# A change to a kernel

A Trainium2 kernel in raw Bass. Each change is traced through the code before it is run; then its result is given, and at the end why.

## The inputs

From the reference program:

~~~python
kernel_name = 'mk_metaformer_d4_conv_nhwc128_r4_e77193'
~~~

The reference program's inputs, by name, type and shape:

~~~text
x: float32 [2, 32, 32, 32]
L0_conv_in_proj_w: float32 [128, 32]
L0_conv_conv_w: float32 [64, 1, 3, 3]
L0_conv_conv_b: float32 [64]
L0_conv_x_proj_w: float32 [4, 40, 64]
L0_conv_dt_projs_w: float32 [4, 64, 8]
L0_conv_dt_projs_b: float32 [4, 64]
L0_conv_A_logs: float32 [256, 16]
L0_conv_Ds: float32 [256]
L0_conv_ln_w: float32 [64]
L0_conv_ln_b: float32 [64]
L0_conv_out_proj_w: float32 [32, 64]
L0_ffn_W: float32 [32, 32]
L0_ffn_V: float32 [32, 32]
L0_ffn_gamma: float32 [32]
L0_ffn_beta: float32 [32]
L1_conv_W: float32 [3, 3, 32, 32]
L1_conv_beta: float32 [3]
L1_conv_v: float32 [3]
L1_conv_bias: float32 [3]
L1_ffn_gate_w: float32 [16, 32]
L1_ffn_gate_b: float32 [16]
L1_ffn_weight1: float32 [16, 33, 128]
L1_ffn_weight2: float32 [16, 129, 32]
L2_conv_coefs: float32 [32, 32, 15]
L2_conv_bias: float32 [1, 1, 1, 32]
L2_conv_diag_bias: float32 [1, 1, 1, 32]
L2_ffn_W: float32 [32, 32]
L2_ffn_V: float32 [32, 32]
L2_ffn_gamma: float32 [32]
L2_ffn_beta: float32 [32]
L3_conv_Wq: float32 [32, 32]
L3_conv_Wk: float32 [32, 32]
L3_conv_Wv: float32 [32, 32]
L3_conv_pos1: float32 [1, 1, 2, 64, 64]
L3_conv_pos2: float32 [1, 1, 2, 16, 16]
L3_conv_pos3: float32 [1, 1, 2, 256, 256]
L3_conv_pos4: float32 [1, 1, 2, 4, 4]
L3_conv_Wo: float32 [32, 32]
L3_conv_bo: float32 [32]
L3_ffn_gate_w: float32 [16, 32]
L3_ffn_gate_b: float32 [16]
L3_ffn_weight1: float32 [16, 33, 128]
L3_ffn_weight2: float32 [16, 129, 32]
~~~

## The kernel

This version passes the check below. Parts that the changes do not touch are left out, as marked.

~~~python
import itertools
import numpy as np
import concourse.bass as bass
from concourse import mybir
from contextlib import ExitStack
F32 = mybir.dt.float32
BF16 = mybir.dt.bfloat16
I32 = mybir.dt.int32
ACT = mybir.ActivationFunctionType
ALU = mybir.AluOpType
AX_X = mybir.AxisListType.X
NB, SIDE, C = 2, 32, 32
T = SIDE * SIDE
R = NB * C
# ... lines 15 to 17 left out
NW = (SIDE // WIN) ** 2
POS = WIN * WIN
L = NB * POS
RANK = 8
BANK = 512
# ... lines 23 to 29 left out
class Signals(dict):
    def __init__(self, nc, ctx):
        super().__init__()
        self.nc, self.ctx = nc, ctx
# ... lines 34 to 36 left out
class Chain:
    def __init__(self, eng, sem):
        self.eng, self.sem, self.n = eng, sem, 0
# ... lines 40 to 43 left out
def build_program(nc, io):
    with ExitStack() as ctx:
        sig = Signals(nc, ctx)
        chain_n = {"dve": 0, "act": 0, "pool": 0}
        def sb(name, shape, dt=F32, stack=ctx):
            return stack.enter_context(nc.sbuf_tensor(name, shape, dt))
        def ps(name, shape, dt=F32, stack=ctx):
            return stack.enter_context(nc.psum_tensor(name, shape, dt))
# ... lines 52 to 57 left out
        ident = sb("ident", [128, 128])
        ones64 = sb("ones64", [R, R])
        eps6 = sb("eps6", [128, 1])
        eps5 = sb("eps5", [128, 1])
        x = sb("x", [R, T])
        xn_one = sb("xn_one", [R + 1, T])
        xn = xn_one[0:R]
        xn_tok = sb("xn_tok", [128, T // 128, R])
        ln_sq = sb("ln_sq", [128, 2, 4 * R])
        ln_stat = sb("ln_stat", [128, 2, 4, 4 * NB])
        ln_warm = sb("ln_warm", [128, 1])
        stream = sb("stream", [128, BANK], BF16)
        def keep_streaming(pe, dump, n):
            for _ in range(n):
# ... lines 72 to 86 stand in the diff
                t = (4 * h + j) * 128
                ins = pe.transpose(self.turned[h][:, j * R:(j + 1) * R], x[:, t:t + 128], ident[0:R, 0:R])
                if j == 3:
                    ins.then_inc(sig["ln_turned"], 1)
            def turn_back(self, pe, h, j):
                if j == 0:
                    pe.wait_ge(*self.at("ln_scaled", h))
                ins = pe.transpose(self.back[h][:, j * 128:(j + 1) * 128], xn_tok[:, 4 * h + j], ident[:])
                if j == 3:
                    ins.then_inc(sig["ln_back"], 1)
            def pe(self, pe, fill):
                for move in (self.turn, self.turn_back):
                    for h in range(2):
                        for j in range(4):
                            move(pe, h, j)
                    if move == self.turn:
                        keep_streaming(pe, self.dump, fill)
            def dve(self, dve):
# ... lines 105 to 112 stand in the diff
                    dve.scalar_tensor_tensor(by_token(tok(h)), spread(ln_stat[:, h, 0]), -1.0 / C, by_token(self.turned[h]),
                                             ALU.mult, ALU.add).then_inc(sig["ln_centred"], 1)
                for h in range(2):
                    dve.wait_ge(*self.at("ln_squared", h))
                    dve.tensor_reduce(ln_stat[:, h, 1], by_token(ln_sq[:, h]), AX_X, ALU.add).then_inc(sig["ln_square"], 1)
                for h in range(2):
# ... lines 119 to 122 left out
            def act_roots(self, act, h):
                act.wait_ge(*self.at("ln_square", h))
                act.activation(ln_stat[:, h, 2], ln_stat[:, h, 1], ACT.Sqrt, bias=self.eps[:, 0:1], scale=1.0 / C).then_inc(sig["ln_sd"], 1)
            def act(self, act):
                act.activation(ln_warm[:], self.eps[:], ACT.Sqrt)
# ... lines 128 to 130 left out
                for h in range(2):
                    self.act_roots(act, h)
                for h in range(2):
                    act.wait_ge(*self.at("ln_back", h))
                    act.copy(xn[:, h * BANK:(h + 1) * BANK], self.back[h]).then_inc(sig["ln_out"], 1)
            def wait_out(self, eng, h=1):
# ... lines 137 to 170 stand in the diff
            conv = sb("conv", [128, NW, POS], stack=st)
            w_out = sb("w_out", [128, R], stack=st)
            ln_w = sb("ln_w", [128, 1], stack=st)
            ln_b = sb("ln_b", [128, 1], stack=st)
            skip = sb("skip", [L, 4, D], stack=st)
            tok_skip = sb("tok_skip", [L, NW, D], stack=st)
# ... lines 177 to 184 left out
            above = sb("above", [128, 2, NW * L], stack=st)
# ... lines 186 to 188 left out
            with ExitStack() as s2:
# ... lines 190 to 197 left out
                perm = sb("perm", [L, 4, L], stack=s2)
                padded = sb("padded", [128, SIDE + 2, SIDE + 2], stack=s2)
                acc = sb("acc", [128, SIDE // 2, SIDE], stack=s2)
                pick_f = y_l[0:96, 0:2].rearrange("p k w d -> p (k w d)").rearrange("p (n m) -> p n m", n=NS)
                with ExitStack() as s3:
                    p_a = ps("p_a", [128, T], stack=s3)
# ... lines 204 to 216 stand in the diff
                                         (skip, "skip"), (pick_f, "pick"), (w_out, "w_out"),
                                         (ln_w, "ln_w"), (ln_b, "ln_b"), (unperm, "unperm")):
                                sp.dma_start(t[:] if t is not pick_f else t, io[n]).then_inc(sig["load_scan"], 16)
# ... lines 220 to 241 stand in the diff
                            pe.wait_ge(sig["padded_in"], 2)
                            for wy in range(2):
                                for k in range(9):
                                    last = pe.matmul(p_a[:, wy * BANK:wy * BANK + WIN * SIDE], taps[:, k], tap_rows(k, WIN * wy, WIN), start=(k == 0), stop=(k == 8))
                                last.then_inc(sig["conv_upper"], 1)
# ... lines 247 to 253 stand in the diff
                            for k in range(1, 8):
                                link(dve.scalar_tensor_tensor(acc[:], tap_rows(k, MID, MID), w_conv[:, k:k + 1], acc[:], ALU.mult, ALU.add))
                            dve.scalar_tensor_tensor(acc[:], tap_rows(8, MID, MID), w_conv[:, 8:9], acc[:], ALU.mult, ALU.add).then_inc(sig["conv_lower"], 1)
                            unchain(link, "dve")
# ... lines 258 to 265 stand in the diff
                                               p_v[:, h * BANK:(h + 1) * BANK].rearrange("p (y x) -> p y x", y=16),
                                               ACT.Copy).then_inc(sig["padded_in"], 1)
                            act.wait_ge(sig["load_in"], 64)
                            link(act.activation(decay[:], decay[:], ACT.Exp))
                            link(act.activation(decay[:], decay[:], ACT.Copy, scale=-1.0))
                            act.wait_ge(sig["z"], 1)
                            act.activation(z_gate[:], p_z[:], ACT.Silu)
# ... lines 273 to 275 left out
                            upper = [p_a[:, wy * BANK:wy * BANK + WIN * SIDE].rearrange("p (y x) -> p y x", y=WIN) for wy in range(2)]
# ... lines 277 to 284 left out
                with ExitStack() as s3:
                    p_t = ps("p_t", [L, NW * D], stack=s3)
                    p_w = ps("p_w", [128, 128], stack=s3)
                    p_s = ps("p_s", [128, 4, BANK], stack=s3)
                    NPAIR = NW // 2
                    with nc.Block() as block:
                        @block.gpsimd
                        def _(pool):
                            pool.tensor_copy(pick[:], pick_f)
                            pool.memset(zeros[:], 0.0)
                            pool.tensor_tensor(skip[:, 0:2], skip[:, 0:2], skip[:, 2:4], ALU.add).then_inc(sig["skip_pairs"], 1)
                            pool.wait_ge(sig["skip_pairs"], 1)
                            pool.tensor_tensor(skip[:, 0], skip[:, 0], skip[:, 1], ALU.add).then_inc(sig["skip_pairs"], 1)
                            pool.wait_ge(sig["skip_pairs"], 2)
                            pool.wait_ge(sig["tok_copied"], 2)
                            pool.tensor_tensor(tok_skip[:], tok[:], skip[:, 0:1].broadcast_to([L, NW, D]), ALU.mult)
                        @block.tensor
                        def _(pe):
                            for w in range(NW):
                                for b in range(NB):
                                    rows = slice(b * D, (b + 1) * D)
                                    last = pe.matmul(p_t[b * POS:(b + 1) * POS, w * D:(w + 1) * D], conv[rows, w], ident[rows, rows],
# ... lines 307 to 327 left out
                        def _(dve):
                            for h in range(2):
                                dve.wait_ge(sig["tok_turned"], h + 1)
                                dve.tensor_copy(tok[:, 8 * h:8 * h + 8].rearrange("p w d -> p (w d)"), p_t[:, h * BANK:(h + 1) * BANK]).then_inc(sig["tok_copied"], 1)
                            dve.wait_ge(sig["step_weight"], 1)
                            for back in range(2):
                                rows = slice(back * D, (back + 1) * D)
                                dve.tensor_copy(w_dt[rows, :, back * D:(back + 1) * D],
                                                p_w[rows, :].rearrange("p (k d) -> p k d", k=2))
                            for i in range(0, NPAIR, 2):
                                dve.wait_ge(sig["seq_made"], i + 1)
                                copy_seq(i, dve.tensor_copy).then_inc(sig["seq_copied_even"], 1)
                        @block.scalar
                        def _(act):
                            act.activation(ln_one[:, 0:1], ln_one[:, 0:1], ACT.Ln, bias=1.0)
                            act.activation(ln_one[:, 1:2], ln_one[:, 1:2], ACT.Exp).then_inc(sig["ln_one"], 1)
                            for i in range(1, NPAIR, 2):
                                act.wait_ge(sig["seq_made"], i + 1)
                                copy_seq(i, act.copy).then_inc(sig["seq_copied_odd"], 1)
                with ExitStack() as s3:
                    p_bc = ps("p_bc", [128, 4, BANK], stack=s3)
                    p_d = ps("p_d", [128, 4, BANK], stack=s3)
# ... lines 350 to 358 left out
                    with nc.Block() as block:
                        @block.tensor
                        def _(pe):
                            for i in range(NCH):
                                k, c = cols(i)
                                if i >= 4:
                                    pe.wait_ge(sig["step_read"], i - 3)
                                pe.matmul(p_d[:, i % 4], w_dt[:, k], seqf[:, k, c], start=True, stop=True).then_inc(sig["step_made"], 1)
                                if i < 4:
                                    for kb in range(2):
                                        last = pe.matmul(p_bc[kb * R:(kb + 1) * R, i], w_bc[:, kb], seqf[:, kb, c], start=True, stop=True)
                                    last.then_inc(sig["bc_made"], 1)
                            pe.wait_ge(sig["log1"], 1)
                            keep_streaming(pe, p_d[:, 0], 18)
                        @block.scalar
                        def _(act):
                            act.wait_ge(sig["ln_one"], 1)
                            for i in range(NCH):
# ... lines 377 to 379 left out
                                act.activation(above[:, k, c], p_d[:, i % 4], ACT.Relu, bias=b_dt[:, k:k + 1]).then_inc(sig["step_read"], 1)
# ... lines 381 to 391 left out
                        def _(dve):
                            for i in range(NCH + 1):
# ... lines 394 to 407 left out
                                if i >= 1:
# ... lines 409 to 411 left out
                                    dve.scalar_tensor_tensor(above[:, k, c], above[:, k, c], ln_one[:, 0:1], drive[:, k, c],
# ... lines 413 to 419 left out
                            dve.tensor_tensor(step[:, k, c], step[:, k, c], above[:, k, c], ALU.add).then_inc(sig["softplus"], 1)
# ... lines 421 to 423 left out
                        def _(sp):
                            for i, s in enumerate(("part_hi", "part_mid", "part_lo")):
                                sp.wait_ge(sig[s], 4)
                                for k in range(2):
                                    for dst, row in ((b_parts, 0), (c_parts, 32)):
                                        sp.dma_start(dst[32 * i:32 * i + 32, k], part[i][k * R + row:k * R + row + 32]).then_inc(sig["parts_stacked"], 16)
                            sp.wait_ge(sig["parts_stacked"], 192)
            with ExitStack() as s2:
# ... lines 432 to 434 left out
                p_bb = ps("p_bb", [128, 2, UC], stack=s2)
                p_cb = ps("p_cb", [128, UC], stack=s2)
                p_y = ps("p_y", [L, HW8, 128], stack=s2)
# ... lines 438 to 469 left out
                with nc.Block() as block:
                    @block.tensor
                    def _(pe):
                        def sum_states(v, w, n):
                            for j in range(w, w + n):
                                last = pe.matmul(p_y[:, j], hc[:, v % RING, j * L:(j + 1) * L], ident[:],
                                                 start=False, stop=(v % NS == NS - 1 and j % 4 == 3))
                            return last
                        def clear_sums():
                            for w in (0, 4):
                                pe.matmul(p_y[:, w:w + 4].rearrange("p w d -> p (w d)"), zeros[:], stream[:], start=True, stop=False)
                        def in_order(dst, w, n, orders, first, skips, last):
                            out = dst.rearrange("p w d -> p (w d)")
                            if skips:
                                pe.matmul(out, ident[:], tok_skip[:, w:w + n].rearrange("p w d -> p (w d)"), start=first, stop=False)
                            for i, k in enumerate(orders):
                                ins = pe.matmul(out, unperm[:, k], y_l[:, k, w:w + n].rearrange("p w d -> p (w d)"),
                                                start=(first and not skips and i == 0), stop=(last and i == len(orders) - 1))
                            return ins
                        for u in range(NU + RING):
                            if u < NU:
# ... lines 491 to 504 left out
                                if u < RING:
                                    keep_streaming(pe, p_y[:, 0:4].rearrange("p w d -> p (w d)"), 4)
# ... lines 507 to 537 left out
                        for h in range(2):
                            pe.wait_ge(sig["y_normed"], h + 1)
                            for w in range(HW8 * h, HW8 * (h + 1)):
                                for b in range(NB):
                                    rows = slice(b * POS, (b + 1) * POS)
                                    last = pe.matmul(p_img[b * D:(b + 1) * D, w * POS:(w + 1) * POS], y_tok[rows, w], ident[rows, rows], start=True, stop=True)
                            last.then_inc(sig["y_turned"], 1)
                            if h == 0:
                                keep_streaming(pe, p_y[:, 0:4].rearrange("p w d -> p (w d)"), 5)
                        for h in range(2):
# ... lines 548 to 550 left out
                            keep_streaming(pe, p_y[:, 0:4].rearrange("p w d -> p (w d)"), (2, 4)[h])
                    @block.scalar
                    def _(act):
# ... lines 554 to 589 left out
                        act.activation(ln_warm[:], eps5[:], ACT.Sqrt)
# ... lines 591 to 594 left out
                        def roots(h):
                            w = slice(HW8 * h, HW8 * (h + 1))
                            act.wait_ge(sig["y_sqsum"], h + 1)
                            act.activation(stat[:, 2, w], stat[:, 1, w], ACT.Sqrt, bias=eps5[:, 0:1], scale=1.0 / D).then_inc(sig["y_sd"], 1)
# ... lines 599 to 664 left out
                    def _(pool):
                        pool.memset(d_a[:].rearrange("p u (w l) -> p (u w) l", l=L)[:, :, 0:1], 0.0).then_inc(sig["first_decay_zero"], 1)
                        for u in range(NU):
                            if u in (0, 2 + NS, 2 + 2 * NS):
                                k, c0, _ = unit(NS * (u // NS + 1))
                                c = slice(c0, c0 + UC)
                                pool.tensor_tensor(step[:, k, c], step[:, k, c], above[:, k, c], ALU.add).then_inc(sig["softplus"], 1)
# ... lines 672 to 685 left out
        more(nc, io, locals())
def more(nc, io, loc):
    ctx, sig, sb, ps, chain, unchain, Norm = (loc[k] for k in ("ctx", "sig", "sb", "ps", "chain", "unchain", "Norm"))
    keep_streaming, stream = loc["keep_streaming"], loc["stream"]
    x, xn, ident, eps5, eps6, ones64, xn_tok = (loc[k] for k in ("x", "xn", "ident", "eps5", "eps6", "ones64", "xn_tok"))
    xn_one = loc["xn_one"]
# ... lines 692 to 694 left out
    def recurrent(tag, swept, use, beside):
        per_use = {"load": 48}
        s = lambda name: sig["rec_" + name] if name not in ("state", "preact") else sig[tag + name]
        at = lambda name, n: (s(name), use * per_use.get(name, 1) + n)
        with ExitStack() as st:
# ... lines 700 to 707 left out
            with ExitStack() as s2:
                p_a = ps(tag + "p_a", [128, T], stack=s2)
                p_b = ps(tag + "p_b", [128, T], stack=s2)
                p_w = ps(tag + "p_w", [128, NB, BANK], stack=s2)
                quarter = lambda b, h: slice((2 * b + h) * C, (2 * b + h + 1) * C)
                both = lambda b: slice(2 * b * C, 2 * (b + 1) * C)
                norm = Norm(p_a, p_b, eps5)
                with nc.Block() as block:
                    @block.sync
                    def _(sp):
                        for t, src in ((w, io[tag + "_W"]), (v, io[tag + "_V"]), (gb, io[tag + "_gb"])):
                            sp.dma_start(t[:], src).then_inc(s("load"), 16)
                        beside.load(sp)
                        sp.wait_ge(*at("load", 48))
                    @block.tensor
                    def _(pe):
                        norm.pe(pe, 11)
                        pe.wait_ge(*at("load", 48))
                        if swept:
                            beside.pe_sum(pe, p_a)
                        norm.wait_out(pe, 1)
# ... lines 729 to 733 left out
                        if swept:
                            beside.pe_square_sum(pe, p_a)
                            keep_streaming(pe, norm.dump, 18)
                            pe.wait_ge(*at("shift", 1))
                            keep_streaming(pe, norm.dump, 5)
                        else:
                            keep_streaming(pe, p_a[:, 0:BANK], 11)
                            pe.wait_ge(*at("shift", 1))
                            keep_streaming(pe, p_a[:, 0:BANK], 4)
                    @block.vector
                    def _(dve):
                        link = chain(dve, "dve")
                        norm.dve(dve)
                        if swept:
                            beside.dve_spread(dve, link, p_a)
# ... lines 749 to 764 left out
                    def _(act):
                        norm.act(act)
                        act.wait_ge(*at("stats", 1))
                        act.activation(mv[hi, 4:5], mv[hi, 1:2], ACT.Sqrt, bias=eps5[hi, 0:1]).then_inc(s("sd"), 1)
                        if swept:
                            beside.act_root(act, p_a)
                        act.wait_ge(*at("shift", 1))
                        for h, c in halves():
                            act.activation(by_batch[hi, c, 0], p_w[quarter(0, h), 0], ACT.Identity, bias=mv[hi, 6:7], scale=mv[hi, 5:6])
                    @block.gpsimd
                    def _(pool):
                        pool.memset(yx[0:C, 0:NB * T], 0.0)
            with ExitStack() as s2:
                p_z = ps(tag + "p_z", [128, 2, BANK], stack=s2)
                if not swept:
                    HALF, BULK = T // 2, T - 128
                    FILL, STEP, WINDOW, LEAST = 512, 473, 3413, 3290
                    p_step = p_z[0:C, 0].rearrange("p (n b) -> p n b", b=NB)
                    front = beside(s2, by_batch)
                    with nc.Block() as block:
                        @block.tensor
                        def _(pe):
                            def fill(columns):
                                parts = (columns + BANK - 1) // BANK
                                each = columns // parts // 16 * 16
                                for _ in range(parts):
                                    pe.matmul(p_z[:, 1, 0:each], stream[:, 0:128], stream[:, 0:each], start=True, stop=True)
# ... lines 792 to 823 left out
                            assert not columns and next(others, None) is None
                        @block.scalar
                        def _(act):
                            for t in range(T):
                                act.wait_ge(s("preact"), t + 1)
                                act.activation(yx[0:C, NB * (t + 1):NB * (t + 2)], p_step[:, t % 2], ACT.Sigmoid).then_inc(s("state"), 1)
                        @block.vector
                        def _(dve):
                            dve.wait_ge(s("state"), HALF)
                            front.add_states(dve, 0)
                            front.dve(dve)
                            dve.wait_ge(s("state"), BULK)
                            front.add_states(dve, 1)
                            front.dve_bulk(dve)
                        @block.gpsimd
                        def _(pool):
                            front.pool(pool)
                    front.rest(p_z)
                else:
                    p_f = ps(tag + "p_f", [C, BANK], stack=s2)
                    p_g = ps(tag + "p_g", [R, BANK], stack=s2)
                    p_fill = ps(tag + "p_fill", [128, BANK], stack=s2)
                    SEG = 16
                    NSEG = T // SEG
# ... lines 848 to 855 left out
                    def flock(i, f, at):
                        total = NSEG - SWEEPS + 1 + i // SEG
                        first, end = (0, NSEG // 2) if f == 0 else (NSEG // 2, total)
                        return end - first, slice(SEG * first + at, SEG * (end - 1) + at + 1, SEG)
                    with nc.Block() as block:
                        @block.tensor
                        def _(pe):
                            for i in range(SWEEPS * SEG):
                                if i == 2 * SEG - 4:
                                    beside.pe_gram(pe, p_g)
                                for f in range(2):
# ... lines 867 to 869 left out
                                    pe.matmul(p_z[0:C, f, 0:NB * n], v[:, 0:C], by_batch[:, cols], start=True, stop=True).then_inc(s("preact"), 1)
                                if i == 0:
                                    keep_streaming(pe, p_fill[:], 4)
                                else:
                                    pe.matmul(p_fill[:, 0:BESIDE], stream[:, 0:128], stream[:, 0:BESIDE], start=True, stop=True)
                            keep_streaming(pe, p_fill[:], 3)
                            pe.wait_ge(s("differ"), 1)
                            pe.matmul(p_f[:, 0:1], ones64[0:C, 0:C], count[:], start=True, stop=True).then_inc(s("differs"), 1)
                            keep_streaming(pe, p_fill[:], 2)
                            pe.wait_ge(s("flag"), 1)
                            again = pe.value_load(flag[0:1, 0:1], min_val=0, max_val=1)
                            with pe.If(again != 0):
                                with pe.Fori(0, T, UNROLL) as t0:
                                    for u in range(UNROLL):
                                        pe.wait_ge(s("state_again"), t0 + u + 1)
                                        pe.matmul(p_z[:, u % 2, 0:NB], v[:], yx[:, bass.ds(NB * t0 + NB * u, NB)], start=True, stop=True).then_inc(s("preact_again"), 1)
                        @block.scalar
                        def _(act):
                            for i in range(SWEEPS * SEG):
                                for f in range(2):
# ... lines 890 to 893 left out
                                    act.activation(by_batch[0:C, cols], p_z[0:C, f, 0:NB * n].rearrange("p (n b) -> p n b", b=NB), ACT.Sigmoid).then_inc(s("state"), 1)
# ... lines 895 to 898 left out
                            with act.If(again != 0):
                                with act.Fori(0, T, UNROLL) as t0:
                                    for u in range(UNROLL):
                                        act.wait_ge(s("preact_again"), t0 + u + 1)
                                        act.activation(yx[0:C, bass.ds(NB * t0 + NB * (u + 1), NB)], p_z[0:C, u % 2, 0:NB], ACT.Sigmoid).then_inc(s("state_again"), 1)
# ... lines 904 to 920 left out
            p_moving = ps(tag + "p_moving", [128, BANK], stack=st)
            with nc.Block() as block:
                @block.tensor
                def _(pe):
                    keep_streaming(pe, p_moving[:], 11)
                @block.vector
                def _(dve):
                    dve.tensor_tensor(x[0:C], x[0:C], by_batch[0:C, 1:T + 1, 0], ALU.add)
                    dve.wait_ge(*at("moved", 1))
                    dve.tensor_tensor(x[C:R], x[C:R], xn[C:R], ALU.add)
                @block.scalar
                def _(act):
                    act.activation(xn[C:R], by_batch[0:C, 1:T + 1, 1], ACT.Copy).then_inc(s("moved"), 1)
    with ExitStack() as st:
# ... lines 935 to 950 left out
        class Filter:
            def load(self, sp):
                sp.dma_start(wf[:], io["bin_w"]).then_inc(sig["load_bin"], 16)
                sp.dma_start(sc[:], io["bin_s"]).then_inc(sig["load_bin"], 16)
            def pe_sum(self, pe, p):
                pe.wait_ge(sig["w_sum"], 1)
                pe.matmul(p[0:R, BANK - 1:BANK], ones64[:], sm[:, 0:1], start=True, stop=True).then_inc(sig["w_total"], 1)
            def pe_square_sum(self, pe, p):
                pe.wait_ge(sig["w_sqsum"], 1)
                pe.matmul(p[0:R, T - 1:T], ones64[:], sm[:, 2:3], start=True, stop=True).then_inc(sig["w_sqtotal"], 1)
# ... lines 961 to 973 left out
            def pe_gram(self, pe, p):
                pe.wait_ge(sig["gram_rows"], 1)
                pe.matmul(p[:, 0:30], ones64[:], gram[:].rearrange("p a b -> p (a b)"), start=True, stop=True).then_inc(sig["gram"], 1)
# ... lines 977 to 1018 left out
        p_a = ps("b1p_a", [128, T], stack=st)
        p_b = ps("b1p_b", [128, T], stack=st)
        p_c = ps("b1p_c", [128, 2, BANK], stack=st)
        PART = BANK // 2
        norm = Norm(p_a, p_b, eps6)
# ... lines 1024 to 1026 left out
        with nc.Block() as block:
            @block.gpsimd
            def _(pool):
                pool.memset(pad1[:], 0.0).then_inc(sig["bin_zero"], 1)
            @block.tensor
            def _(pe):
                norm.pe(pe, 11)
                norm.wait_out(pe)
                keep_streaming(pe, norm.dump, 28)
                pe.wait_ge(sig["acts"], 1)
                pe.wait_ge(sig["acts_further"], 1)
                for n in range(2):
                    for k in range(NPAIRS):
                        for h in range(2):
                            y0 = 16 * h + 8 * n + k % K1
                            x0 = 0 if k < K1 else 2
                            last = pe.matmul(p_c[h * R:(h + 1) * R, n, 0:PART], wc[:, k], pad1[:, y0:y0 + 8, x0:x0 + SIDE],
                                             start=(k == 0), stop=(k == NPAIRS - 1))
                    last.then_inc(sig["bin_conv"], 1)
            @block.scalar
            def _(act):
                norm.act(act)
                for n in range(NACT):
                    act.wait_ge(sig["act_in"], n + 1)
                    act.activation(sg[:, n], sg[:, n], ACT.Sign).then_inc(sig["act_sign"], 1)
                act.wait_ge(sig["acts"], 1)
                act.copy(further, inner).then_inc(sig["acts_further"], 1)
            @block.vector
            def _(dve):
                link = chain(dve, "dve")
                norm.dve(dve)
                norm.wait_out(dve)
# ... lines 1059 to 1076 left out
    def experts(tag, use):
        per_use = {"load": 96, "logits": 4, "weights": 2, "w_turned": 2, "w_tok": 2, "pool_read": 2, "spread": 2}
        s = lambda name: sig["moe_" + name]
        at = lambda name, n: (s(name), use * per_use.get(name, 1) + n)
        G = NB * E
        NTG = T // 128
        with ExitStack() as st:
# ... lines 1084 to 1102 left out
            p_a = ps(tag + "p_a", [128, T], stack=st)
            p_b = ps(tag + "p_b", [128, T], stack=st)
            p_l2 = ps(tag + "p_l", [128, 2, BANK], stack=st)
            p_t = ps(tag + "p_t", [128, 2, BANK], stack=st)
            norm = Norm(p_a, p_b, eps5)
            p_l = p_l2[0:G].rearrange("p h n -> p (h n)")
            p_m = p_a[0:G]
            p_pool, p_e, p_r = p_a[0:R, 0:G], p_b[0:C, BANK:BANK + G], p_a[0:G, BANK:BANK + C]
            p_x = [p_l2[h * R:(h + 1) * R, h] for h in range(2)]
            PER = NTG // 2
            with nc.Block() as block:
                @block.sync
                def _(sp):
                    for t, n in ((gate, tag + "_gate"), (w1, tag + "_w1"), (w2, tag + "_w2"), (b2, tag + "_b2"), (own, "own")):
                        sp.dma_start(t[:], io[n]).then_inc(s("load"), 16)
                    sp.dma_start(pooled[3 * C:], io["own_one"]).then_inc(s("load"), 16)
                    sp.wait_ge(*at("load", 96))
                @block.gpsimd
                def _(pool):
                    pool.memset(pooled[0:3 * C], 0.0).then_inc(s("zeros"), 1)
                @block.tensor
                def _(pe):
                    fill = lambda n: keep_streaming(pe, norm.dump, n)
                    norm.pe(pe, 11)
                    pe.wait_ge(*at("load", 96))
                    for h, c in halves():
                        norm.wait_out(pe, h)
                        for dst in (p_l, p_m):
                            pe.matmul(dst[:, c], gate[:], xn_one[:, c], start=True, stop=True).then_inc(s("logits"), 1)
# ... lines 1132 to 1156 left out
                    pe.transpose(p_r, outs[:].rearrange("p b e -> p (b e)"), ident[0:C, 0:C]).then_inc(s("out_turned"), 1)
                    fill(2)
                    pe.wait_ge(*at("outb", 1))
                    for h, c in halves():
                        pe.matmul(p_x[h], outb[:].rearrange("p b c -> p (b c)"), wt[:, c], start=True, stop=True).then_inc(s("spread"), 1)
# ... lines 1162 to 1168 left out
                def _(act):
                    norm.act(act)
                    act.activation(warm[:, 0:1], eps5[:], ACT.Exp)
                    act.wait_ge(*at("logits", 4))
                    act.wait_ge(*at("neg_max", 1))
                    act.activation(pr[:], p_m, ACT.Exp, bias=small[:, 0:1], accum_out=small[:, 1:2]).then_inc(s("exp"), 1)
                    act.activation(warm[:, 1:2], eps5[:], ACT.Gelu)
                    act.wait_ge(*at("pooled", 1))
                    act.wait_ge(*at("zeros", 1))
                    take_pooled(1, act.copy)
                    act.wait_ge(*at("hidden", 1))
                    act.activation(hid[:], p_t[:, 0, 0:G], ACT.Gelu).then_inc(s("gelu"), 1)
                @block.vector
                def _(dve):
                    link = chain(dve, "dve")
                    norm.dve(dve)
# ... lines 1185 to 1194 left out
                    dve.tensor_scalar(shares[:], ident[0:G, 0:G], small[:, 2:3], None, ALU.mult).then_inc(s("weights"), 1)
# ... lines 1196 to 1210 left out
                    for h, c in halves():
                        dve.wait_ge(*at("spread", h + 1))
                        dve.tensor_tensor(x[:, c], x[:, c], p_x[h], ALU.add)
                    unchain(link, "dve")
    experts("L1", 0)
    with ExitStack() as st:
# ... lines 1217 to 1225 left out
        p_a = ps("e2p_a", [128, T], stack=st)
        p_b = ps("e2p_b", [128, T], stack=st)
        p_c = ps("e2p_c", [128, 2, BANK], stack=st)
        p_r = ps("e2p_r", [128, 2, BANK], stack=st)
        norm = Norm(p_a, p_b, eps6)
        xi = xn[:].rearrange("p (i j) -> p i j", j=SIDE)
        with nc.Block() as block:
            @block.sync
            def _(sp):
                sp.dma_start(ew[:], io["eq_w"]).then_inc(sig["load_eq"], 16)
                sp.dma_start(eb[:], io["eq_b"]).then_inc(sig["load_eq"], 16)
                sp.wait_ge(sig["load_eq"], 32)
            @block.tensor
            def _(pe):
                norm.pe(pe, 6)
                pe.wait_ge(sig["load_eq"], 32)
                norm.wait_out(pe)
                turned = xn[:].rearrange("p (i j) -> p j i", j=SIDE)
# ... lines 1244 to 1246 left out
                for h in range(2):
                    last = pe.matmul(half(h)[0], ew[:, 10], turned[:, 16 * h:16 * h + 16], start=False, stop=True)
# ... lines 1249 to 1263 left out
                keep_streaming(pe, norm.dump, 17)
            @block.scalar
            def _(act):
                norm.act(act)
            @block.vector
            def _(dve):
                link = chain(dve, "dve")
                norm.dve(dve)
                norm.wait_out(dve)
# ... lines 1273 to 1295 left out
    with ExitStack() as st:
# ... lines 1297 to 1407 left out
        class Front:
            @staticmethod
            def load(sp):
                loads = [(aq, "at_q"), (ak, "at_k"), (av, "at_v"), (ae1, "at_e1"), (ae3, "at_e3"), (pos1, "pos1"), (pos2, "pos2"),
                         (pos3, "pos3"), (pos4, "pos4"), (abo, "at_bo"), (ao, "at_o"), (aow, "at_ow"), (centre, "centre"), (spread_var, "spread_var")]
                for t, n in loads:
                    sp.dma_start(t if n in ("at_v", "at_e3") else t[:], io[n]).then_inc(sig["load_at"], 16)
            def __init__(self, stack, by_batch):
                self.by_batch = by_batch
                self.p_tok, self.p_back = ps("atp_tok", [128, BANK], stack=stack), ps("atp_back", [128, BANK], stack=stack)
                self.p_q, self.p_e = ps("atp_q", [128, 2, BANK], stack=stack), ps("atp_e", [128, 2, BANK], stack=stack)
                self.early_banks = [self.p_q[:, 0], self.p_q[:, 1], self.p_e[:, 0], self.p_e[:, 1]]
                self.turn_banks = [self.p_tok[:], self.p_back[:]]
# ... lines 1421 to 1430 left out
            def turn(self, pe, part):
                a, b = self.PARTS[part]
                together = 2 if (b - a) % 2 == 0 else 3
                for t in range(a, b):
# ... lines 1435 to 1438 left out
                    ins = pe.transpose(self.p_tok[:, t * R:(t + 1) * R], x[:, t * 128:(t + 1) * 128], ident[0:R, 0:R])
                    if t == b - 1:
                        ins.then_inc(sig["part_turned"], 1)
            def turn_back(self, pe, part):
                a, b = self.PARTS[part]
                for t in range(a, b):
                    if (t - a) % 2 == 0:
                        yield 540, 2 * 128 * min(2, b - t)
                    if t == a:
                        pe.wait_ge(sig["part_scaled"], part + 1)
                    ins = pe.transpose(self.p_back[:, t % 4 * 128:(t % 4 + 1) * 128], xn_two[:, t - a], ident[:])
                    if t == b - 1:
                        ins.then_inc(sig["part_back"], 1)
            def norm(self, dve, link, part):
# ... lines 1453 to 1455 left out
                turned = by_token(self.p_tok[:, a * R:b * R])
# ... lines 1457 to 1462 left out
                link(dve.tensor_reduce(total, turned, AX_X, ALU.add))
                link(dve.scalar_tensor_tensor(tok, spread(total), -1.0 / C, turned, ALU.mult, ALU.add))
# ... lines 1465 to 1483 left out
            def centre_old(self, pe):
                pe.wait_ge(sig["weights_in"], 2 * EARLY)
                pe.matmul(self.p_tok[:, 0:128], centre[:, 0], x[:, T - 128:T], start=True, stop=False).then_inc(sig["last_centred"], 1)
# ... lines 1487 to 1490 left out
            def sum_squares(self, pe):
                pe.wait_ge(sig["squared"], 1)
                pe.matmul(self.p_back[:, 0:128], spread_var[:], by_chan[:, 1], start=True, stop=True).then_inc(sig["last_centred"], 1)
# ... lines 1494 to 1507 left out
            def project(self, pe, part, g, dst, order):
                a, b = self.PARTS[part]
                first = True
                for r, n, src in strips(g, xo[:, WITHIN[g]], 4 * a, 4 * (b - a)):
                    out = dst[:, r * SIDE:(r + n) * SIDE].rearrange("p (v y x) -> p v y x", y=n, x=8 if g == 0 else 16)
                    for y in range(0, n, 4):
                        yield 570, 4 * 128
                        if first:
                            pe.wait_ge(sig["xo_made"], order)
                            first = False
# ... lines 1518 to 1705 left out
            def rest(self, p_z):
                p_tok, p_back, p_q, p_e = self.p_tok, self.p_back, self.p_q, self.p_e
                p_t, p_o = p_z, p_e[:, 1]
                p_x = [p_e[h * R:(h + 1) * R, 0] for h in range(2)]
# ... lines 1710 to 1724 left out
                with nc.Block() as block:
                    @block.tensor
                    def _(pe):
# ... lines 1728 to 1769 left out
                        def mix_run(i):
                            g, half, _, _ = RUNS[i]
                            was_read(pe, f"b{i}")
                            pe.matmul(p_x[half], aow[:, WITHIN[g]], og[:, i % 2], start=(i in (0, 2)), stop=(i == 3)).then_inc(sig["at_mixed"], 1)
# ... lines 1774 to 1780 left out
                        def turn_across(name, n):
                            pe.wait_ge(sig["cross_normed"], 2 - n)
                            free(name)
                            pe.transpose(ring(name)[:, 0:128], o_tok[:, n], ident[:]).then_inc(sig["ring_made"], 1)
# ... lines 1785 to 2045 left out
    with ExitStack() as st:
        o_tok = sb("o_tok", [128, T // 128, NB, C], stack=st)
        p_o = ps("fp_o", [128, T // 128 * R], stack=st)
        with nc.Block() as block:
            @block.tensor
            def _(pe):
                for j in range(T // 128):
                    last = pe.transpose(p_o[:, j * R:(j + 1) * R], x[:, j * 128:(j + 1) * 128], ident[0:R, 0:R])
                last.then_inc(sig["out_turned"], 1)
            @block.vector
            def _(dve):
                dve.wait_ge(sig["out_turned"], 1)
                dve.tensor_copy(o_tok[:].rearrange("p j b c -> p (j b c)"), p_o[:]).then_inc(sig["out_tok"], 1)
            @block.sync
            def _(sp):
                sp.wait_ge(sig["out_tok"], 1)
                for b in range(NB):
                    sp.dma_start(io["out"][b].rearrange("(j p) c -> p j c", p=128), o_tok[:, :, b, :]).then_inc(sig["stored"], 16)
                sp.wait_ge(sig["stored"], 32)
# ... lines 2065 to 2219 left out
def kernel(**inputs):
# ... lines 2221 to 2224 left out
    io = {n: nc.dram_tensor(f"in_{n}", a.shape, mybir.dt.from_np(a.dtype), kind="ExternalInput").ap()
          for n, a in arrays.items()}
    io["out"] = nc.dram_tensor("out_x", (NB, T, C), F32, kind="ExternalOutput").ap()
# ... lines 2228 to 2230 left out
~~~

## The check

Each version is built for the chip and then run in the instruction-level simulator with its race detector on. The run must end, and the outputs must be finite and agree with the reference within bounds. A version can fail by a data race, a semaphore race, a deadlock, NaN or inf, wrong values, a read of memory that it has not written, or a refusal by the build. The simulator fills memory that was never written with NaN and refuses most reads of bytes that still belong to an earlier tile.

## Change 1, to the kernel above

~~~diff
--- before.py
+++ after.py
@@ -72,15 +72,18 @@
                 pe.matmul(dump, stream[:, 0:128], stream[:], start=True, stop=True)
         ln_uses = [0]
         class Norm:
-            def __init__(self, p_tok, p_back, eps):
-                self.k, self.eps = ln_uses[0], eps
+            def __init__(self, p_tok, p_back, eps, tokens=None):
+                self.k, self.eps, self.first = ln_uses[0], eps, tokens is not None
                 ln_uses[0] += 1
                 bank = lambda h: h * BANK
-                self.turned = [p_tok[:, bank(h):bank(h) + 4 * R] for h in range(2)]
+                if self.first:
+                    self.turned = [tokens[:, 4 * h:4 * h + 4].rearrange("p j r -> p (j r)") for h in range(2)]
+                else:
+                    self.turned = [p_tok[:, bank(h):bank(h) + 4 * R] for h in range(2)]
                 self.back = [p_back[0:R, bank(h):bank(h) + BANK] for h in range(2)]
                 self.dump = p_back[:, 0:BANK]
             def at(self, name, h):
-                return sig[name], 2 * self.k + h + 1
+                return sig[name], 2 * (self.k - (name == "ln_turned")) + h + 1
             def step(self, i, h):
                 return sig["ln_step"], 4 * self.k + 2 * i + h + 1
             def turn(self, pe, h, j):
@@ -105,8 +108,11 @@
                 by_token = lambda t: t.rearrange("p (g c) -> p g c", c=C)
                 spread = lambda t: t.rearrange("p (g a) -> p g a", a=1).broadcast_to([128, 4 * NB, C])
                 tok = lambda h: xn_tok[:, 4 * h:4 * h + 4].rearrange("p j r -> p (j r)")
+                if self.first:
+                    dve.wait_ge(sig["load_x"], 32)
                 for h in range(2):
-                    dve.wait_ge(*self.at("ln_turned", h))
+                    if not self.first:
+                        dve.wait_ge(*self.at("ln_turned", h))
                     dve.tensor_reduce(ln_stat[:, h, 0], by_token(self.turned[h]), AX_X, ALU.add).then_inc(sig["ln_step"], 1)
                 for h in range(2):
                     dve.wait_ge(*self.step(0, h))
@@ -137,34 +143,6 @@
                 eng.wait_ge(sig["ln_out"], 2 * self.k + h + 1)
             def wait_tokens(self, eng):
                 eng.wait_ge(sig["ln_scaled"], 2 * self.k + 2)
-        with ExitStack() as st:
-            x_tok = sb("x_tok", [128, T // 128, NB, C], stack=st)
-            p_x = ps("p_x", [R, T], stack=st)
-            with nc.Block() as block:
-                @block.sync
-                def _(sp):
-                    sp.dma_start(ident[:], io["ident"]).then_inc(sig["load_const"], 16)
-                    for b in range(NB):
-                        sp.dma_start(x_tok[:, :, b, :], io["x"][b].rearrange("(j p) c -> p j c", p=128)).then_inc(sig["load_x"], 16)
-                    sp.wait_ge(sig["load_const"], 16)
-                @block.gpsimd
-                def _(pool):
-                    pool.memset(eps6[:], 1e-6)
-                    pool.memset(eps5[:], 1e-5)
-                    pool.memset(ones64[:], 1.0)
-                    pool.memset(stream[:], 1.0)
-                @block.tensor
-                def _(pe):
-                    pe.wait_ge(sig["load_x"], 32)
-                    pe.wait_ge(sig["load_const"], 16)
-                    for j in range(T // 128):
-                        last = pe.transpose(p_x[:, j * 128:(j + 1) * 128], x_tok[:, j].rearrange("p b c -> p (b c)"), ident[:])
-                    last.then_inc(sig["x_turned"], 1)
-                @block.vector
-                def _(dve):
-                    dve.memset(xn_one[R:R + 1], 1.0)
-                    dve.wait_ge(sig["x_turned"], 1)
-                    dve.tensor_copy(x[:], p_x[:])
         with ExitStack() as st:
             z_gate = sb("z_gate", [128, T], stack=st)
             seq = sb("seq", [128, 2, NW, L], stack=st)
@@ -204,13 +182,19 @@
                     p_b = ps("p_b", [128, T], stack=s3)
                     p_v = ps("p_v", [128, T], stack=s3)
                     p_z = ps("p_z", [128, T], stack=s3)
-                    norm = Norm(p_a, p_b, eps6)
+                    x_tok = above[:].rearrange("p k n -> p (k n)")[:, 0:T // 128 * R].rearrange("p (j r) -> p j r", r=R)
+                    norm = Norm(p_a, p_b, eps6, x_tok)
+                    p_x = p_z[0:R]
+                    AHEAD = 7
                     MID = SIDE // 2
                     tap_rows = lambda k, y0, n: padded[:, k // 3 + y0:k // 3 + y0 + n, k % 3:k % 3 + SIDE]
                     taps = step[:].rearrange("p k n -> p (k n)")[:, 0:9 * 128].rearrange("p (k m) -> p k m", k=9)
                     with nc.Block() as block:
                         @block.sync
                         def _(sp):
+                            sp.dma_start(ident[:], io["ident"]).then_inc(sig["load_const"], 16)
+                            for b in range(NB):
+                                sp.dma_start(x_tok[:, :, b * C:(b + 1) * C], io["x"][b].rearrange("(j p) c -> p j c", p=128)).then_inc(sig["load_x"], 16)
                             for t, n in ((w_in, "w_in"), (w_conv, "w_conv"), (b_conv, "b_conv"), (decay, "a_log")):
                                 sp.dma_start(t[:], io[n]).then_inc(sig["load_in"], 16)
                             for t, n in ((w_bc, "w_bc"), (xw, "xw"), (dtw, "dtw"), (b_dt, "b_dt"), (perm, "perm"),
@@ -220,22 +204,38 @@
                             sp.wait_ge(sig["load_scan"], 16 * 11)
                         @block.gpsimd
                         def _(pool):
-                            pool.memset(padded[:], 0.0).then_inc(sig["border_zero"], 1)
+                            pool.memset(eps6[:], 1e-6)
+                            pool.memset(eps5[:], 1e-5)
+                            pool.memset(ones64[:], 1.0)
+                            pool.memset(stream[:], 1.0).then_inc(sig["set_by_pool"], 1)
+                            pool.memset(padded[:], 0.0).then_inc(sig["set_by_pool"], 1)
                             pool.memset(w_dt[:], 0.0)
                             pool.memset(ln_one[:], 0.0)
+                            pool.wait_ge(sig["load_const"], 16)
                             pool.wait_ge(sig["load_in"], 64)
                             for k in range(9):
                                 last = pool.tensor_scalar(taps[:, k], ident[:], w_conv[:, k:k + 1], None, ALU.mult)
                             last.then_inc(sig["taps"], 1)
                         @block.tensor
                         def _(pe):
-                            norm.pe(pe, 6)
+                            pe.wait_ge(sig["set_by_pool"], 1)
+                            keep_streaming(pe, norm.dump, AHEAD)
+                            pe.wait_ge(sig["load_x"], 32)
+                            pe.wait_ge(sig["load_const"], 16)
+                            for j in range(T // 128):
+                                last = pe.transpose(p_x[:, j * 128:(j + 1) * 128], x_tok[:, j], ident[:])
+                            last.then_inc(sig["x_turned"], 1)
+                            keep_streaming(pe, norm.dump, 11)
+                            for h in range(2):
+                                for j in range(4):
+                                    norm.turn_back(pe, h, j)
                             pe.wait_ge(sig["load_in"], 64)
                             for h in range(2):
                                 c = slice(h * BANK, (h + 1) * BANK)
                                 norm.wait_out(pe, h)
                                 pe.matmul(p_v[:, c], w_in[:, 0], xn[:, c], start=True, stop=True).then_inc(sig["xv"], 1)
                             z_half = lambda h: pe.matmul(p_z[:, h * BANK:(h + 1) * BANK], w_in[:, 1], xn[:, h * BANK:(h + 1) * BANK], start=True, stop=True)
+                            pe.wait_ge(sig["x_turned"], 2)
                             z_half(0)
                             z_half(1).then_inc(sig["z"], 1)
                             pe.wait_ge(sig["taps"], 1)
@@ -247,7 +247,10 @@
                         @block.vector
                         def _(dve):
                             link = chain(dve, "dve")
+                            dve.memset(xn_one[R:R + 1], 1.0)
                             norm.dve(dve)
+                            dve.wait_ge(sig["x_turned"], 1)
+                            dve.tensor_copy(x[:], p_x).then_inc(sig["x_turned"], 1)
                             dve.wait_ge(sig["load_in"], 64)
                             dve.wait_ge(sig["padded_in"], 2)
                             link(dve.tensor_scalar(acc[:], tap_rows(0, MID, MID), w_conv[:, 0:1], None, ALU.mult))
@@ -258,8 +261,9 @@
                         @block.scalar
                         def _(act):
                             link = chain(act, "act")
+                            act.wait_ge(sig["set_by_pool"], 1)
                             norm.act(act)
-                            act.wait_ge(sig["border_zero"], 1)
+                            act.wait_ge(sig["set_by_pool"], 2)
                             for h in range(2):
                                 act.wait_ge(sig["xv"], h + 1)
                                 act.activation(padded[:, 1 + 16 * h:17 + 16 * h, 1:1 + SIDE],
~~~

### Trace

1. The diff, hunk by hunk.
 - `Norm.__init__` takes `tokens`. `self.first` chooses SBUF slices for `self.turned` instead of PSUM, and `at` shifts the `ln_turned` count down by one use.
 - `Norm.dve`: the first use waits on `load_x` 32 and not on `ln_turned`.
 - The whole opening block goes: `x_tok`, the old `p_x`, the ident and x loads, four Pool memsets, eight transposes, the ones-row memset and the copy to `x`.
 - The first scan block aliases `x_tok` on `above`, sets `p_x = p_z[0:R]`, and issues the loads on sync.
 - Pool gets the memsets, `set_by_pool` in place of `border_zero`, and a `load_const` wait.
 - PE gets seven streaming matmuls, the x transposes, eleven more streaming matmuls, explicit `turn_back` calls and a wait `x_turned` 2.
 - DVE gets the ones-row memset and the copy to `x`.
 - ACT gets `set_by_pool` waits of 1 and 2.

2. Shapes. T = 1024, R = 64, so `x_tok` is `T // 128 * R` = 512 fp32 columns, viewed as [128, 8, 64]. `above` is `[128, 2, NW * L]`. NW·POS = SIDE² = 1024 whatever WIN is, so NW·L = 2048 and the flat width is 4096. The view fits. `tokens[:, 4*h:4*h+4]` merges to 256 columns, and `by_token` makes 8 groups of 32, matching `4 * NB` in `ln_stat`. The h = 1 slice covers j = 4..7, the last four. The DMA destination `x_tok[:, :, b*C:(b+1)*C]` is [128, 8, 32], the same shape as the source `(j p) c -> p j c`. Column b·32+c within j is the same layout the old `p b c -> p (b c)` gave.

3. Does anything else own the `above` bytes during this block? `above` is made with `stack=st`, before `s2`, so the name exists and the allocation is live. Its printed writer is `act.activation(above[:, k, c], p_d..., ACT.Relu...)` in a later block, after this one ends. The lines between are partly left out, but no printed line of the first block touches `above` under another name. Taps sit on `step`, and `pick_f` sits on `y_l`. Nothing printed conflicts.

4. Semaphore counts for `ln_turned`. Use k = 0 never calls `turn`, so it adds nothing. Use k = 1 waits 2·(1−1)+h+1 = 1 and 2, and its `turn` increments at j = 3 for each h reach 1 and 2. Use k = 2 waits 3 and 4, reached in turn. The last use follows the same line. `ln_scaled`, `ln_back`, `ln_centred`, `ln_squared`, `ln_square` and `ln_sd` still count from k, and use 0 still makes those increments. `norm.pe` is not called for use 0, but the new PE code calls `turn_back` for h = 0, 1 and j = 0..3, so `ln_back` receives its two increments. `ln_step` is 4·k+2·i+h+1, untouched.

5. Loads before reads. DVE waits `load_x` 32 before its first `tensor_reduce` on `x_tok`. Two DMAs give 16 each, so 32 means both are complete, and the Trainium skill's page "DMA: Bandwidth & Descriptors" says only the full count means all data has landed. PE waits `load_x` 32 and `load_const` 16 before `pe.transpose(p_x[...], x_tok[:, j], ident[:])`. Pool waits `load_const` 16 before reading `ident` in `tensor_scalar`. The `turn_back` use of `ident` comes later on PE. The removed sync wait on `load_const` is covered by the PE and Pool waits inside the block, so later blocks see `ident` as well.

6. Pool constants. The memsets of `eps6`, `eps5` and `ones64` carry no increment; `stream` carries the first. ACT waits `set_by_pool` 1 and then reads `self.eps` = `eps6` in `norm.act`. Could `eps6` still be unwritten? The skill's GPSIMD page says consecutive Pool instructions are not a barrier between cores, which sounds like a danger. Yet the same page says core k starts N+1 only when its share of N is finished, and an instruction completes when all eight cores are done. Completion of the `stream` memset over all 128 partitions therefore implies every core finished its `eps6` share. That closes the suspicion for the reader on ACT. PE reads `stream`, the incremented instruction itself.

7. `padded`. Its memset is the second increment of `set_by_pool`, and ACT waits 2 before writing the inside of `padded`. Both increments come from one engine in order, so the wait for 1 can only be met by `stream`. DVE and PE read `padded` after `padded_in` 2. The border is ordered through ACT's wait.

8. PSUM. `p_a`, `p_b`, `p_v`, `p_z` at 1024 fp32 each take two banks, eight in all, unchanged. `p_x` is the lower 64 partitions of `p_z`. Transposes j = 0..3 fill bank 0 of it, 4..7 bank 1; no output crosses a bank. DVE reads `p_x` after `x_turned` 1, which is on the last transpose, and MATMULs complete in program order. The next PE writer of `p_z` is `z_half(0)`, after `pe.wait_ge(sig["x_turned"], 2)`, and that second increment is on the DVE copy. So write, read and rewrite are ordered. ACT reads `p_z` after `z`.

9. `x_turned` has two incrementers, PE then DVE. Could the wait for 1 be met by the other one? DVE's increment follows its own wait, so value 1 is always PE's and 2 is always DVE's. No ambiguity.

10. The dump bank. `norm.dump` is `p_b` bank 0. Streaming of 7 and then 11 matmuls goes there, followed by `turn_back` h = 0 into the same bank on the same queue. ACT reads `back[0]` only after `ln_back` 1; by then PE writes bank 1 for h = 1, or `p_v`. No streaming follows `turn_back` in the new text, and `x` transposes go to `p_z`. During the DVE copy, PE is in `p_b` or `p_v`, never `p_z`.

11. DVE order and new operands. `dve.memset(xn_one[R:R + 1], 1.0)` writes partition 64; ACT writes `xn` on 0..63, so they are disjoint. `tensor_copy(x[:], p_x)` is [64, 1024] on both sides, from PSUM to SBUF, legal for DVE. The first-use reduce and `scalar_tensor_tensor` take SBUF inputs `ln_stat` and `x_tok`, both starting at partition 0. Input `x_tok` and output `xn_tok` are separate tensors. The DVE dependency on `ln_stat` keeps its `ln_step` wait.

12. Who reads `x` in the first block? `turn` would, but it is not called for use 0. In the printed lines `x` is next read in later blocks, after the copy. ACT's left-out lines are unchanged, and the printed ones read `p_v`, `p_z`, `decay` and `p_a`.

13. Deadlock. Sync issues with no wait before the loads. Pool reaches both `set_by_pool` increments with no wait. PE passes `set_by_pool`, then the loads, and increments `x_turned` before needing anything from DVE. DVE centres after `load_x`, ACT squares and takes roots, DVE scales, PE turns back, ACT copies out. DVE then meets `x_turned` 1, long since available, and increments to 2. PE does `p_v` without DVE, then passes 2. DVE's later `padded_in` wait depends on ACT and `xv`, both before PE's wait for 2. No cycle.

14. Removed memory. The old `x_tok` and `p_x` sat in a closed stack, and no printed line names them afterwards except through the new definitions. Every removed initialisation (`eps6`, `eps5`, `ones64`, `stream`, `ident`, the ones row, `x`) has a new writer.

15. Weighing. No fault follows from the printed lines. The riskiest new access is `p_x` sharing banks with the z projection, and `pe.wait_ge(sig["x_turned"], 2)` closes it. Next is ACT's read of `eps6`, closed by per-core order before `stream` completes. The remaining doubt lies in left-out lines. The forecast is that the version passes.

Verdict before the run: it passes the check (chance of passing: 87 in 100).

### Result

The version passed the check. It also gave the right result on a Trainium2 chip.

## Why change 1 passed

A near version failed with a data race:

~~~text
RaceCondition: Serialization hazard (Pool instruction with Q7 core 4 writing SBUF partitions 64-79 then Pool instruction with Q7 core 0 writing SBUF partitions 64-79): the earlier instruction is Pool instruction #21 and engine Pool is only synchronized with Pool instructions through #4 when the current instruction issues; two Q7 cores both reading, or both writing, the same 16 SBUF partitions at the same time can corrupt data and hang the Pool engine (seen on trn2 hardware). Make the Pool engine wait for the earlier instruction's completion before it issues the current one.
Earlier instruction:
[cut]
~~~

From that version to this one:

~~~diff
--- before.py
+++ after.py
@@ -217,5 +217,4 @@
                                 last = pool.tensor_scalar(taps[:, k], ident[:], w_conv[:, k:k + 1], None, ALU.mult)
                             last.then_inc(sig["taps"], 1)
-                            pool.memset(xn_one[R:R + 1], 1.0)
                         @block.tensor
                         def _(pe):
@@ -249,4 +248,5 @@
                         def _(dve):
                             link = chain(dve, "dve")
+                            dve.memset(xn_one[R:R + 1], 1.0)
                             norm.dve(dve)
                             dve.wait_ge(sig["x_turned"], 1)
~~~

The change moves `xn_one[R:R + 1]` out of a removed block into the first scan block, where Pool has a long run of work with no waits on itself. `R` is 64, so the row is on partition 64. Here `dve.memset(xn_one[R:R + 1], 1.0)` keeps it off Pool.

The near version put the same memset on Pool after the `taps` loop. The deciding rule comes from the message: two Q7 cores must not both write the same 16 partitions at once, and Pool must wait for the earlier instruction. Cores count from the operand's start partition. An operand starting at 0 puts core 4 on 64-79; one starting at 64 puts core 0 there. The message says Pool was synchronised with itself only through #4, while #21 was open. Instruction #21 is likely the last `taps` `tensor_scalar`; the message does not name its line. The bytes differ, yet the partitions coincide.

The Pool operands printed in this block that remain are whole tiles, `taps[:, k]` or `w_conv[:, k:k + 1]`, all starting at partition 0, so each core stays on its own partitions. The DVE row and ACT's `xn` rows 0 to 63 are disjoint.

The other delicate place, `p_x` inside `p_z`, is held by `pe.wait_ge(sig["x_turned"], 2)` before `z_half(0)`. A version without that wait is not run.

The trace in hindsight. The forecast was right. Steps 4, 5, 8 and 13 carry it: the shifted `ln_turned` counts, the load waits, the bank handover and the absence of a cycle all hold on recount. No step's conclusion is false here. Step 3 names only one printed writer of `above`; `dve.scalar_tensor_tensor(above[:, k, c], above[:, k, c], ln_one[:, 0:1], drive[:, k, c],` writes it too, in the same later block, so the step's conclusion stands. Step 11 cleared the ones-row memset against ACT's partitions, but did not ask why the engine matters: on Pool it collides by core. Step 6 considered core order only for `eps6`, and did not check that the Pool operands start at partition 0. Steps 3 and 12 leaned on left-out lines for other users of `above` and `x`; the simulator pass settles that doubt for the simulator, and the chip run gave the right result.

To carry over. When a memset of a row at a non-zero start partition is moved between engines, check whether Pool would have an earlier unwaited instruction starting at another partition, since a different Q7 core may then touch the same 16 partitions even though the bytes differ.
